# A change to a kernel

A Trainium2 kernel in Tile for eight cores. Each change is traced through the code before it is run; then its result is given, and at the end why.

## The reference

~~~python
import numpy as np
import jax
import jax.numpy as jnp
def _softmax(x, axis=-1):
    return jax.nn.softmax(x, axis=axis)
def _gelu(x):
    return jax.nn.gelu(x, approximate=True)
def _silu(x):
    return jax.nn.silu(x)
def _sigmoid(x):
    return jax.nn.sigmoid(x)
def _layernorm(x, axis=-1, eps=1e-05):
    m = jnp.mean(x, axis=axis, keepdims=True)
    v = jnp.var(x, axis=axis, keepdims=True)
    return (x - m) / jnp.sqrt(v + eps)
def _scatter_add(tgt, idx, src, axis=0):
    return tgt.at[idx].add(src)
def _segment_sum(src, seg, n):
    return jax.ops.segment_sum(src, seg, n)
kernel_name = 'mk_sandwich_d1_jaxref_r2_cc0a2e'
def setup_float32(seed: int=0):
    np.random.seed(seed)
    _w = jnp.asarray
    def _L0_attn_setup():
        import jax, jax.numpy as jnp
        import numpy as np
        B, S, D = (8, 1024, 512)
        key = jax.random.key(0)
        x = jax.random.normal(key, (B, S, D), dtype=jnp.float32)
        return {'x': x}
    _L0_attn_in = _L0_attn_setup()
    def _L0_ffn_setup():
        import jax, jax.numpy as jnp
        import numpy as np
        NUM_EXPERTS = 8
        TOP_K = 2
        D_MODEL = 512
        EXPERT_CAP = 256
        B, S = (4, 1024)
        key = jax.random.key(0)
        ks = jax.random.split(key, 4)
        scale = 1.0 / np.sqrt(D_MODEL)
        x = jax.random.normal(ks[0], (B, S, D_MODEL), dtype=jnp.float32)
        gate_w = jax.random.normal(ks[1], (D_MODEL, NUM_EXPERTS), dtype=jnp.float32) * scale
        w1 = jax.random.normal(ks[2], (NUM_EXPERTS, D_MODEL, EXPERT_CAP), dtype=jnp.float32) * scale
        b1 = jnp.zeros((NUM_EXPERTS, EXPERT_CAP), dtype=jnp.float32)
        w2 = jax.random.normal(ks[3], (NUM_EXPERTS, EXPERT_CAP, D_MODEL), dtype=jnp.float32) * (1.0 / np.sqrt(EXPERT_CAP))
        b2 = jnp.zeros((NUM_EXPERTS, D_MODEL), dtype=jnp.float32)
        return {'x': x, 'gate_w': gate_w, 'w1': w1, 'b1': b1, 'w2': w2, 'b2': b2}
    _L0_ffn_in = _L0_ffn_setup()
    _d = {'L0_attn_x': _L0_attn_in['x'], 'L0_ffn_gate_w': _L0_ffn_in['gate_w'], 'L0_ffn_w1': _L0_ffn_in['w1'], 'L0_ffn_b1': _L0_ffn_in['b1'], 'L0_ffn_w2': _L0_ffn_in['w2'], 'L0_ffn_b2': _L0_ffn_in['b2']}
    _x0 = _d['L0_attn_x']
    _d['L0_attn_x'] = jax.random.normal(jax.random.fold_in(jax.random.key(0), 1), (8, 1024, 512), dtype=_x0.dtype)
    del _x0
    return _d
def reference_float32(L0_attn_x, L0_ffn_gate_w, L0_ffn_w1, L0_ffn_b1, L0_ffn_w2, L0_ffn_b2):
    def _L0_attn_ref(x):
        import jax, jax.numpy as jnp
        import numpy as np
        B, S, D = (8, 1024, 512)
        scores = jnp.einsum('bid,bjd->bij', x, x)
        attn = jax.nn.softmax(scores, axis=1)
        context = jnp.einsum('bij,bjd->bid', attn, x)
        return context
    def _L0_ffn_ref(x, gate_w, w1, b1, w2, b2):
        import jax, jax.numpy as jnp
        import numpy as np
        NUM_EXPERTS = 8
        TOP_K = 2
        D_MODEL = 512
        EXPERT_CAP = 256
        B, S = (4, 1024)
        Bx, Sx, D = x.shape
        xt = x.reshape(-1, D)
        gates = jax.nn.softmax(xt @ gate_w, axis=-1)
        topk_g, topk_i = jax.lax.top_k(gates, TOP_K)
        tok_w = topk_g.sum(axis=-1)
        sel = (topk_i[:, :, None] == jnp.arange(NUM_EXPERTS)[None, None, :]).any(axis=1)
        h = jax.nn.gelu(jnp.einsum('nd,edh->enh', xt, w1) + b1[:, None, :], approximate=False)
        y = jnp.einsum('enh,ehd->end', h, w2) + b2[:, None, :]
        out = jnp.einsum('end,ne,n->nd', y, sel.astype(x.dtype), tok_w)
        return out.reshape(Bx, Sx, D)
    x = L0_attn_x
    x = x + _layernorm(_L0_attn_ref(_layernorm(x, axis=-1)), axis=-1)
    x = x + _layernorm(_L0_ffn_ref(_layernorm(x, axis=-1), L0_ffn_gate_w, L0_ffn_w1, L0_ffn_b1, L0_ffn_w2, L0_ffn_b2), axis=-1)
    return x
_drawn_inputs = setup_float32
def setup_float32(seed=0):
    import zlib
    import numpy as np
    out = dict(_drawn_inputs(seed))
    spreads = {'L0_ffn_b1': (0.0, 0.1), 'L0_ffn_b2': (0.0, 0.1)}
    factors = {}
    for name, (base, spread) in spreads.items():
        noise = np.random.default_rng([zlib.crc32(name.encode()), seed]).standard_normal(out[name].shape)
        drawn = base * np.exp(spread * noise) if base else spread * noise
        out[name] = jnp.asarray(drawn.astype(out[name].dtype))
    for name, factor in factors.items():
        out[name] = (out[name] * factor).astype(out[name].dtype)
    return out
def setup_inputs():
    return {k: jnp.asarray(v).astype(jnp.bfloat16) for k, v in setup_float32(0).items()}
def reference(**inputs):
    out = reference_float32(**{k: v.astype(jnp.float32) for k, v in inputs.items()})
    return jax.tree.map(lambda v: v.astype(jnp.bfloat16), out)
~~~

## The kernel

This version passes the check below.

~~~python
import contextlib
import concourse.bass as bass
from concourse import mybir
from concourse.libnrt import (
    PhysicalAddress,
    get_dma_mask_from_physical,
    logical_to_physical_core_id,
)
from concourse.masks import make_identity
ACT = mybir.ActivationFunctionType
ALU = mybir.AluOpType
AX = mybir.AxisListType
ET = mybir.EngineType
BF = mybir.dt.bfloat16
F32 = mybir.dt.float32
I32 = mybir.dt.int32
U32 = mybir.dt.uint32
EPS = 1e-5
NE = 8
D = 512
NT = 8
LIMIT = 128
def input_shard_spec():
    return {"L0_attn_x": (("core_a", "core_b", "hbm"), None, None)}
def kernel(tc, ins, outs):
    nc = tc.nc
    x, gw = ins["L0_attn_x"], ins["L0_ffn_gate_w"]
    w1, b1, w2, b2 = ins["L0_ffn_w1"], ins["L0_ffn_b1"], ins["L0_ffn_w2"], ins["L0_ffn_b2"]
    out = outs[0]
    V, A, G, T, S = nc.vector, nc.scalar, nc.gpsimd, nc.tensor, nc.sync
    groups = [[0, 1], [2, 3, 4], [5, 6, 7]]
    onchip = (0, 2)
    group_of = {i: n for n, g in enumerate(groups) for i in g}
    with (
        tc.tile_pool(name="const", bufs=1) as cp,
        tc.tile_pool(name="big", bufs=1) as bp,
        tc.tile_pool(name="work", bufs=3) as wp,
        tc.tile_pool(name="small", bufs=4) as sp,
        tc.tile_pool(name="dram", bufs=1, space=bass.MemoryType.DRAM) as dp,
        tc.psum_pool(name="ps1", bufs=1) as ps1,
        contextlib.ExitStack() as pools,
    ):
        recv = bp.tile([128, 7, NT, D], BF, name="recv")
        xs = bp.tile([128, NT, D], BF, name="xs")
        gws = cp.tile([128, 4, NE], BF, name="gws")
        b1s = cp.tile([128, NE, 2], BF, name="b1s")
        w1s = bp.tile([128, NE * 1024], BF, name="w1s")
        w2s = bp.tile([128, NE * 1024], BF, name="w2s")
        b2B = bp.tile([128, NE * D], BF, name="b2B")
        xg = [dp.tile([NE * 512, D], BF, name=f"xg{g}") for g in range(len(groups))]
        yg = [dp.tile([NE * 512, D], BF, name=f"yg{g}") for g in range(len(groups))]
        zt = cp.tile([128, D], BF, name="zt")
        G.memset(zt[:], 0.0)
        for t in range(NT):
            S.dma_start(out=xs[:, t, :], in_=x[0, t * 128:(t + 1) * 128, :])
        with nc.allow_non_contiguous_dma("small weights"):
            S.dma_start(out=gws[:], in_=gw.rearrange("(k p) e -> p k e", p=128))
            S.dma_start(out=b1s[:], in_=b1.rearrange("e (c p) -> p e c", p=128))
        x1 = bp.tile([128, NT, D], F32, name="x1")
        xT = x1[:, 0:4].rearrange("p a b -> p (a b)").bitcast(BF).rearrange("p (k t) -> p k t", k=4)
        for h in range(2):
            S.dma_start_transpose(out=xT[:, :, h * 512:(h + 1) * 512], in_=x[0, h * 512:(h + 1) * 512, :])
        def zero(g):
            S.dma_start(out=xg[g][0:1024, :].rearrange("(p r) d -> p r d", p=128),
                        in_=zt[:].unsqueeze(1).to_broadcast([128, 8, D]))
        for g in range(3):
            zero(g)
        for e in range(NE):
            S.dma_start(out=w1s[:, e * 1024:(e + 1) * 1024].rearrange("p (k h) -> p k h", k=4),
                        in_=w1[e].rearrange("(k p) h -> p k h", p=128))
        for e in range(NE):
            S.dma_start(out=w2s[:, e * 1024:(e + 1) * 1024].rearrange("p (c d) -> p c d", c=2),
                        in_=w2[e].rearrange("(c p) d -> p c d", p=128))
        S.dma_start(out=b2B[:], in_=b2[:, :].flatten().partition_broadcast(128))
        A.preload_act_table_set("natural_log_exp_and_others")
        eps = cp.tile([128, 1], F32, name="eps")
        G.memset(eps[:], EPS)
        ident = cp.tile([128, 128], BF, name="ident")
        make_identity(nc, ident[:])
        neg_half = cp.tile([128, 8], F32, name="neg_half")
        G.memset(neg_half[:], -0.5)
        ones_b = cp.tile([128, 128], BF, name="ones_b")
        G.memset(ones_b[:], 1.0)
        xnT = bp.tile([128, 4, 1024], BF, name="xnT")
        P = bp.tile([128, NT, 1024], BF, name="P")
        vhi = bp.tile([128, NT, D], BF, name="vhi")
        xth = xnT[:].rearrange("p k (a b) -> p (k a) b", a=2)
        ob = vhi
        mv0 = cp.tile([128, NT, 2], F32, name="mv0")
        r0 = cp.tile([128, NT], F32, name="r0")
        nb0 = cp.tile([128, NT], F32, name="nb0")
        xG = cp.tile([128, NT, NE], F32, name="xG")
        vG = cp.tile([128, NT, 2, NE], BF, name="vG")
        banks = [ps1.tile([128, 512], F32, name=f"bank{i}") for i in range(2)]
        turns = {"t": 0, "m": 0, "s": 0, "c": 0}
        def tp_turn(bank=None):
            turns["t"] += 1
            b = bank if bank is not None else turns["t"] % 2
            o = turns["t"] // 2 % 2 * 256 if bank is None else 0
            v = banks[b][:, o:o + 256]
            return v.bitcast(BF).rearrange("p (k c) -> p k c", k=4)
        def h_turn():
            turns["m"] += 1
            o = turns["m"] // 2 % 2 * 256
            return banks[turns["m"] % 2][:, o:o + 256].rearrange("p (a b) -> p a b", b=128)
        def m_turn(n, w, bank=None):
            if bank is not None:
                turns["c"] += 1
                o = 256 + turns["c"] % 8 * 32
                return banks[bank][:, o:o + n * w].rearrange("p (a b) -> p a b", b=w)
            turns["s"] += 1
            o = turns["s"] // 2 % 8 * 64
            return banks[turns["s"] % 2][:, o:o + n * w].rearrange("p (a b) -> p a b", b=w)
        upper = cp.tile([128, 128], BF, name="upper")
        G.affine_select(upper[:], ones_b[:], pattern=[[1, 128]], compare_op=ALU.is_gt, fill=0.0,
                        base=0, channel_multiplier=-1)
        iota8 = cp.tile([128, NE], F32, name="iota8")
        G.iota(iota8[:], pattern=[[1, NE]], base=0, channel_multiplier=0,
               allow_small_or_imprecise_dtypes=True)
        row = cp.tile([128, 1], F32, name="row")
        G.iota(row[:], pattern=[[1, 1]], base=-128, channel_multiplier=1, allow_small_or_imprecise_dtypes=True)
        b1f = cp.tile([128, NE * 2], F32, name="b1f")
        G.tensor_copy(b1f[:], b1s[:].rearrange("p e c -> p (e c)"))
        def stats(mv, src):
            st = sp.tile([128, 6], F32, name="st")
            V.bn_stats(st[:], src)
            V.bn_aggr(mv, st[:])
        def stats_pair(t0):
            p2 = slice(t0, t0 + 2)
            st = [sp.tile([128, 6], F32, name="st") for _ in range(2)]
            for q in range(2):
                V.bn_stats(st[q][:], xs[:, t0 + q, :])
            for q in range(2):
                V.bn_aggr(mv0[:, t0 + q, :], st[q][:])
            ve = sp.tile([128, 2], F32, name="ve")
            A.activation(ve[:], mv0[:, p2, 1], ACT.Ln, bias=eps[:])
            A.activation(r0[:, p2], ve[:], ACT.Exp, scale=-0.5)
        def norm_pair(t0):
            p2 = slice(t0, t0 + 2)
            V.scalar_tensor_tensor(nb0[:, p2], mv0[:, p2, 0], -1.0, r0[:, p2], ALU.mult, ALU.mult)
            xn = [wp.tile([128, D], BF, name="xn") for _ in range(2)]
            V.tensor_scalar(xn[0][:], xs[:, t0, :], mv0[:, t0, 0:1], r0[:, t0:t0 + 1], ALU.subtract, ALU.mult)
            A.activation(xn[1][:], xs[:, t0 + 1, :], ACT.Identity, bias=nb0[:, t0 + 1:t0 + 2],
                         scale=r0[:, t0 + 1:t0 + 2])
            for q in range(2):
                tp = tp_turn()
                for k in range(4):
                    T.transpose(tp[:, k, :], xn[q][:, k * 128:(k + 1) * 128], ident[:])
                A.copy(xnT[:, :, (t0 + q) * 128:(t0 + q + 1) * 128], tp)
        def spin(n):
            for _ in range(n):
                T.matmul(banks[1][:], lhsT=zt[:, 0:128], rhs=zt[:], start=True, stop=True)
        scores_pool = contextlib.ExitStack()
        ps2 = scores_pool.enter_context(tc.psum_pool(name="ps2", bufs=3))
        sc = {}
        def score(j, h):
            if h == 0:
                sc[j] = ps2.tile([128, 2, 512], F32, name="s"), sp.tile([128, 2], F32, name="mh")
            s = sc[j][0]
            for k in range(4):
                T.matmul(s[:, h, :], lhsT=xnT[:, k, j * 128:(j + 1) * 128],
                         rhs=xnT[:, k, h * 512:(h + 1) * 512], start=(k == 0), stop=(k == 3))
        def score_max(j, h):
            s, mh = sc[j][:2]
            V.reduce_max(mh[:, h:h + 1], s[:, h, :], axis=AX.X, negate=True)
        def gate_of_x(j):
            xgp = m_turn(2, NE)
            for k in range(4):
                T.matmul(xgp.rearrange("p a b -> p (a b)"), lhsT=xT[:, k, j * 128:(j + 1) * 128],
                         rhs=gcb[:, k].rearrange("p a b -> p (a b)"), start=(k == 0), stop=(k == 3))
            sc[j] += (xgp,)
        def prob(j):
            s, mh, xgp = sc[j]
            nm = sp.tile([128, 1], F32, name="nm")
            V.tensor_tensor(nm[:], mh[:, 0:1], mh[:, 1:2], ALU.min)
            sm = sp.tile([128, 1], F32, name="sm")
            A.activation(P[:, j, :], s[:].rearrange("p a b -> p (a b)"), ACT.Exp, bias=nm[:], accum_out=sm[:])
            V.tensor_copy(xG[:, j, :], xgp[:, 0])
            V.tensor_tensor(xG[:, j, :], xG[:, j, :], xgp[:, 1], ALU.add)
            sc[j] = sm
        def value(j):
            sm = sc[j]
            a = sp.tile([128, 1], F32, name="a")
            V.reciprocal(a[:], sm[:])
            V.tensor_mul(a[:], a[:], r0[:, j:j + 1])
            eng = G if j < 5 else V
            eng.tensor_scalar(vhi[:, j, :], xs[:, j, :], mv0[:, j, 0:1], a[:], ALU.subtract, ALU.mult)
            vg = sp.tile([128, NE], F32, name="vg")
            V.tensor_scalar(vg[:], xG[:, j, :], a[:], None, ALU.mult)
            V.tensor_copy(vG[:, j, 0, :], vg[:])
            V.tensor_tensor(vG[:, j, 1, :], vg[:], vG[:, j, 0, :], ALU.subtract)
        gm = cp.tile([128, NE], F32, name="gm")
        gc = cp.tile([128, 4, NE], F32, name="gc")
        gcb = cp.tile([128, 4, 2, NE], BF, name="gcb")
        def gate_weights():
            gmp = m_turn(1, NE)[:, 0]
            for k in range(4):
                T.matmul(gmp, lhsT=ones_b[:], rhs=gws[:, k, :], start=(k == 0), stop=(k == 3))
            V.tensor_scalar(gm[:], gmp, 1.0 / D, None, ALU.mult)
            V.tensor_tensor(gc[:], gws[:], gm[:].unsqueeze(1).to_broadcast([128, 4, NE]), ALU.subtract)
            V.tensor_copy(gcb[:, :, 0, :], gc[:])
            V.tensor_tensor(gcb[:, :, 1, :], gc[:], gcb[:, :, 0, :], ALU.subtract)
        with tc.manual_schedule(engines={ET.PE, ET.DVE, ET.Activation}):
            spin(10)
            stats_pair(0)
            stats_pair(2)
            norm_pair(0)
            stats_pair(4)
            norm_pair(2)
            spin(2)
            stats_pair(6)
            score(0, 0)
            norm_pair(4)
            score(1, 0)
            norm_pair(6)
            score(2, 0)
            gate_weights()
            score_max(0, 0)
            score_max(1, 0)
            for j in range(NT):
                if j > 2:
                    score(j, 0)
                score(j, 1)
                gate_of_x(j)
                if j > 1:
                    score_max(j, 0)
                score_max(j, 1)
                prob(j)
                if j:
                    value(j - 1)
            value(NT - 1)
        scores_pool.close()
        ps3 = pools.enter_context(tc.psum_pool(name="ps3", bufs=5))
        banks.append(pools.enter_context(tc.psum_pool(name="ps4", bufs=1)).tile([128, 512], F32, name="bank2"))
        nmx = cp.tile([128, NT], F32, name="nmx")
        V.tensor_scalar(nmx[:], mv0[:, :, 0], -1.0, None, ALU.mult)
        tws = cp.tile([128, NT], F32, name="tws")
        ew = cp.tile([128, NT], F32, name="ew")
        xslot = cp.tile([128, NT, 2], U32, name="xslot")
        pos = cp.tile([128, NT, 2], F32, name="pos")
        idf = cp.tile([128, NT, 2], F32, name="idf")
        past = cp.tile([128, NT, 2], F32, name="past")
        yslot = cp.tile([128, NT, 2], U32, name="yslot")
        selb = cp.tile([128, NT, NE], BF, name="selb")
        val = cp.tile([128, NT, NE], BF, name="val")
        oh = cp.tile([128, NT, 2, NE], BF, name="oh")
        mxs = cp.tile([128, NT, 8], F32, name="mxs")
        r2s = cp.tile([128, NT], F32, name="r2s")
        ctx = {}
        def context_mm(i0, j_outer=False, midway=None):
            c = [ps3.tile([128, D], F32, name="c") for _ in range(2)]
            m = m_turn(2, 2 * NE)
            def gate(q):
                sl = slice((i0 + q) * 128, (i0 + q + 1) * 128)
                for j in range(NT):
                    T.matmul(m[:, q, :], lhsT=P[:, j, sl], rhs=vG[:, j].rearrange("p a b -> p (a b)"),
                             start=(j == 0), stop=(j == NT - 1))
            def main(q, j):
                sl = slice((i0 + q) * 128, (i0 + q + 1) * 128)
                T.matmul(c[q][:], lhsT=P[:, j, sl], rhs=vhi[:, j, :], start=(j == 0), stop=(j == NT - 1))
            if j_outer:
                for j in range(NT):
                    main(0, j)
                    main(1, j)
                gate(0)
                gate(1)
            else:
                for q in range(2):
                    for j in range(NT):
                        main(q, j)
                    gate(q)
                    if q == 0 and midway:
                        midway()
            ctx[i0] = [c, m, sp.tile([128, 3], F32, name="vc")[:], sp.tile([128, 2], F32, name="rc"),
                       sp.tile([128, 2], F32, name="ss"), sp.tile([128, 2], F32, name="nbc")]
        def context_v(i0, q):
            c, m, vc, r, ss, nb = ctx[i0]
            if q == 0:
                sq = wp.tile([128, D], BF, name="sq", bufs=2)
                A.activation(sq[:], c[q][:], ACT.Square, scale=D ** -0.5, accum_out=vc[:, 0:1])
            else:
                stats(vc[:, 1:3], c[q][:])
        def rsqrt(out, v, scale, pool):
            if pool:
                G.tensor_scalar(v, v, scale, EPS, ALU.mult, ALU.add)
                G.tensor_tensor(out, v, neg_half[:, 0:2], ALU.pow)
            else:
                A.activation(v, v, ACT.Ln, bias=eps[:], scale=scale)
                A.activation(out, v, ACT.Exp, scale=-0.5)
        def warm():
            wt = sp.tile([128, 1], F32, name="wt", bufs=1)
            A.activation(wt[:], neg_half[:, 0:1], ACT.Gelu)
        def context_r(i0):
            c, m, vc, r, ss, nb = ctx[i0]
            rsqrt(r[:], vc[:, 0:3:2], 1.0, i0 == 6)
            if i0 == 6:
                mS = sp.tile([128, 2, 2 * NE], F32, name="mS", bufs=1)
                A.copy(mS[:], m)
                ctx[i0][1] = mS
        def context_x(i0):
            c, m, vc, r, ss, nb = ctx[i0]
            for q in range(2):
                i = i0 + q
                V.scalar_tensor_tensor(x1[:, i, :], c[q][:], r[:, q:q + 1], xs[:, i, :], ALU.mult, ALU.add)
                sq = wp.tile([128, D], BF, name="sq", bufs=2)
                A.activation(sq[:], x1[:, i, :], ACT.Square, bias=nmx[:, i:i + 1], accum_out=ss[:, q:q + 1])
        def context_r2(i0):
            c, m, vc, r, ss, nb = ctx[i0]
            p2 = slice(i0, i0 + 2)
            r2 = r2s[:, p2]
            rsqrt(r2, ss[:], 1.0 / D, i0 >= 4)
            eng = G if i0 >= 4 else V
            eng.tensor_tensor(nb[:], nmx[:, p2], r2, ALU.mult)
        def context_n(i0, qs=(0, 1)):
            nb = ctx[i0][5]
            for q in qs:
                A.activation(xth[:, i0 + q, :], x1[:, i0 + q, :], ACT.Identity, bias=nb[:, q:q + 1],
                             scale=r2s[:, i0 + q:i0 + q + 1])
        def context_g(i0):
            c, m, vc, r, ss, nb = ctx[i0]
            p2 = slice(i0, i0 + 2)
            lg = sp.tile([128, 2, NE], F32, name="lg")
            ix = sp.tile([128, 2, 8], U32, name="ix")
            for q in range(2):
                V.scalar_tensor_tensor(lg[:, q, :], m[:, q, 0:NE], r[:, q:q + 1], xG[:, i0 + q, :], ALU.mult, ALU.add)
            for q in range(2):
                V.scalar_tensor_tensor(lg[:, q, :], m[:, q, NE:], r[:, q:q + 1], lg[:, q, :], ALU.mult, ALU.add)
            for q in range(2):
                V.max(mxs[:, i0 + q, :], lg[:, q, :])
            for q in range(2):
                V.max_index(ix[:, q, :], mxs[:, i0 + q, :], lg[:, q, :])
            V.tensor_copy(idf[:, p2], ix[:, :, 0:2])
            G.tensor_scalar(past[:, p2], idf[:, p2], 256.0, 896.0 + 128 - LIMIT, ALU.mult, ALU.add)
            o = oh[:, p2]
            V.tensor_tensor(o.rearrange("p a b e -> p (a b) e"), iota8[:].unsqueeze(1).to_broadcast([128, 4, NE]),
                            idf[:, p2].rearrange("p a b -> p (a b)").unsqueeze(2).to_broadcast([128, 4, NE]),
                            ALU.is_equal)
            V.tensor_tensor(selb[:, p2, :], o[:, :, 0, :], o[:, :, 1, :], ALU.add)
        pres = {}
        def count_before(tiles):
            pre = m_turn(len(tiles), NE, 2)
            for q, i in enumerate(tiles):
                g = groups[group_of[i]]
                T.matmul(pre[:, q, :], lhsT=upper[:], rhs=selb[:, i, :], start=True, stop=(i == g[0]))
                for u in g[:g.index(i)]:
                    T.matmul(pre[:, q, :], lhsT=ones_b[:], rhs=selb[:, u, :], start=False, stop=(u == i - 1))
            pres[tiles[0]] = pre
        def slots(tiles):
            n, i0, pre = len(tiles), tiles[0], pres.pop(tiles[0])
            pt = slice(i0, i0 + n)
            V.scalar_tensor_tensor(val[:, pt], selb[:, pt], -128.0, pre, ALU.mult, ALU.add)
            pr = sp.tile([128, 2, 2, NE], F32, name="pr")
            for k in range(2):
                V.tensor_tensor(pr[:, 0:n, k, :], oh[:, pt, k, :], pre, ALU.mult)
            V.reduce_sum(pos[:, pt].rearrange("p a b -> p (a b)"),
                         pr[:, 0:n].rearrange("p a b e -> p (a b) e"), axis=AX.X)
            far = sp.tile([128, 2, 2], F32, name="far")
            V.scalar_tensor_tensor(far[:, 0:n], pos[:, pt], float(LIMIT), past[:, pt], ALU.is_ge, ALU.mult)
            near = sp.tile([128, 2, 2], F32, name="near")
            V.scalar_tensor_tensor(near[:, 0:n], idf[:, pt], 128.0, pos[:, pt], ALU.mult, ALU.add)
            V.tensor_add(xslot[:, pt], far[:, 0:n], near[:, 0:n])
            if any(group_of[i] not in onchip for i in tiles):
                G.tensor_scalar(yslot[:, pt], near[:, 0:n], 1023.0, None, ALU.min)
        scat = [[] for _ in groups]
        def scatter(i):
            gi = group_of[i]
            for k in range(2):
                ins_ = G.indirect_dma_start(
                    out=xg[gi][:, :], out_offset=bass.IndirectOffsetOnAxis(ap=xslot[:, i, k:k + 1], axis=0),
                    in_=xth[:, i, :], in_offset=None)
                for prev in scat[gi]:
                    tc.declare_no_dep(ins_.ins, prev.ins, reason="scatters write disjoint rows")
                scat[gi].append(ins_)
        dmx = cp.tile([128, NT, 8], F32, name="dmx")
        es = cp.tile([128, NT, 8], F32, name="es")
        def gate_probs(t0, t1):
            n = t1 - t0
            d = dmx[:, t0:t1]
            V.tensor_tensor(d, mxs[:, t0:t1], mxs[:, t0:t1, 0:1].to_broadcast([128, n, 8]), ALU.subtract)
            V.tensor_tensor(d, d, r2s[:, t0:t1].unsqueeze(2).to_broadcast([128, n, 8]), ALU.mult)
            A.activation(d, d, ACT.Tanh, scale=0.5)
            e = es[:, t0:t1]
            V.tensor_scalar(e, d, -1.0, 1.0, ALU.mult, ALU.add)
            V.reciprocal(e, e)
            V.scalar_tensor_tensor(e, d, 1.0, e, ALU.add, ALU.mult)
        def token_weights(t0, t1):
            se = sp.tile([128, NT], F32, name="se", bufs=1)
            V.reduce_sum(se[:, t0:t1], es[:, t0:t1], axis=AX.X)
            V.tensor_add(tws[:, t0:t1], es[:, t0:t1, 0], es[:, t0:t1, 1])
            V.reciprocal(tws[:, t0:t1], tws[:, t0:t1])
            V.tensor_mul(tws[:, t0:t1], tws[:, t0:t1], se[:, t0:t1])
            V.scalar_tensor_tensor(ew[:, t0:t1], tws[:, t0:t1], EPS, tws[:, t0:t1], ALU.mult, ALU.mult)
        state = {}
        xbs = {}
        yall = bp.tile([128, NE, D], BF, name="yall")
        ys = [yall, xs, yall]
        Pt = P[:].rearrange("p a b -> p (a b)")
        Q = 4
        xs0 = bp.tile([128, 2 * Q * D], BF, name="xs0")
        xst = [xs0[:], Pt[:, 0:2 * Q * D], Pt[:, 2 * Q * D:4 * Q * D]]
        def fetch(gi, h):
            xb = xst[gi][:, h * Q * D:(h + 1) * Q * D].rearrange("p (k t) -> p k t", k=4)
            S.dma_start_transpose(out=xb, in_=xg[gi][h * 512:(h + 1) * 512, :])
            for q in range(Q):
                xbs[gi, h * Q + q] = xb[:, :, q * 128:(q + 1) * 128]
        def stage_h(gi, b):
            xb = xbs.pop((gi, b))
            h = h_turn()
            for c2 in range(2):
                for k in range(4):
                    o = b * 1024 + k * 256 + c2 * 128
                    T.matmul(h[:, c2, :], lhsT=w1s[:, o:o + 128], rhs=xb[:, k, :], start=(k == 0), stop=(k == 3))
            hT = wp.tile([128, 2, 128], BF, name="hT", bufs=4)
            for c2 in range(2):
                A.activation(hT[:, c2, :], h[:, c2, :], ACT.Gelu, bias=b1f[:, b * 2 + c2:b * 2 + c2 + 1])
            state[gi, b] = hT
        def stage_y(gi, b):
            hT = state.pop((gi, b))
            y = ps3.tile([128, D], F32, name="c")
            ysb = ys[gi][:, b, :]
            for c2 in range(2):
                o = b * 1024 + c2 * 512
                T.matmul(y[:], lhsT=hT[:, c2, :], rhs=w2s[:, o:o + 512], start=(c2 == 0), stop=(c2 == 1))
            V.tensor_tensor(ysb, y[:], b2B[:, b * 512:(b + 1) * 512], ALU.add)
        def store(gi, h):
            S.dma_start(out=yg[gi][h * 512:(h + 1) * 512, :].rearrange("(q p) d -> p q d", p=128),
                        in_=ys[gi][:, h * 4:h * 4 + 4, :])
        selT = {}
        def select(i):
            bs = wp.tile([128, NE, 128], BF, name="bs", bufs=2)
            for h in range(2):
                bc = ps3.tile([128, 4, 128], F32, name="c")
                for e in range(4):
                    T.matmul(bc[:, e, :], lhsT=val[:, i, h * 4 + e:h * 4 + e + 1].to_broadcast([128, 128]),
                             rhs=ident[:], start=True, stop=True)
                A.copy(bs[:, h * 4:h * 4 + 4, :], bc[:])
            st = wp.tile([128, NE, 128], BF, name="selT")
            V.tensor_scalar(st[:], bs[:], row[:], None, ALU.is_equal)
            selT[i] = st
        def combine_pe(i, finish=True):
            st = selT.pop(i)
            f = ps3.tile([128, D], F32, name="c")
            for e in range(NE):
                T.matmul(f[:], lhsT=st[:, e, :], rhs=yall[:, e, :], start=(e == 0), stop=(e == NE - 1))
            if finish:
                finish_a(i, f[:])
            return f[:]
        over = []
        def count_all():
            cnt = m_turn(len(groups), NE, 2)
            for n, g in enumerate(groups):
                for u in g:
                    T.matmul(cnt[:, n, :], lhsT=ones_b[:], rhs=selb[:, u, :], start=(u == g[0]), stop=(u == g[-1]))
            over.append(cnt)
        def load_counts():
            cnt = over.pop()
            top = sp.tile([128, 1], F32, name="top", bufs=1)
            V.reduce_max(top[:], cnt, axis=AX.XY)
            ti = cp.tile([128, 1], I32, name="topi")
            V.tensor_copy(ti[:], top[:])
            over.append(ti)
        def load_all():
            _, vals = nc.values_load_multi_w_load_instructions(
                over[0][0:1, 0:1], engines=[ET.PE, ET.Activation, ET.DVE, ET.Pool, ET.SP], min_val=0, max_val=1024,
                skip_runtime_bounds_check_because="a count of at most 384")
            over.append(vals[0])
        def mend(*tiles):
            with tc.If(over[1] > LIMIT):
                for i in tiles:
                    dense_ffn(i)
        def dense_ffn(i):
            lo = banks[2][:, 0:256]
            hi = banks[2][:, 256:512]
            tp = lo.bitcast(BF).rearrange("p (k c) -> p k c", k=4)
            xd = xs0[:, 0:512].rearrange("p (k c) -> p k c", k=4)
            hd = xs0[:, 512:768].rearrange("p (k c) -> p k c", k=2)
            facc = xs0[:, 1024:2048].bitcast(F32)
            sf = sp.tile([128, NE], F32, name="sf", bufs=1)
            for k in range(4):
                T.transpose(tp[:, k, :], xth[:, i, k * 128:(k + 1) * 128], ident[:])
            V.tensor_copy(xd, tp)
            V.tensor_copy(sf[:], selb[:, i, :])
            V.memset(facc, 0.0)
            with tc.For_i(0, NE, 1) as e:
                h = lo.rearrange("p (a b) -> p a b", b=128)
                for c2 in range(2):
                    for k in range(4):
                        T.matmul(h[:, c2, :], lhsT=w1s[:, bass.ds(e * 1024 + (k * 256 + c2 * 128), 128)],
                                 rhs=xd[:, k, :], start=(k == 0), stop=(k == 3))
                for c2 in range(2):
                    A.activation(hd[:, c2, :], h[:, c2, :], ACT.Gelu, bias=b1f[:, bass.ds(e * 2 + c2, 1)])
                T.matmul(hi[:, 0:128], lhsT=selb[:, i, bass.ds(e, 1)].to_broadcast([128, 128]), rhs=ident[:],
                         start=True, stop=True)
                V.tensor_tensor(hd, hd, hi[:, 0:128].unsqueeze(1).to_broadcast([128, 2, 128]), ALU.mult)
                for q in range(2):
                    for c2 in range(2):
                        T.matmul(hi, lhsT=hd[:, c2, :], rhs=w2s[:, bass.ds(e * 1024 + (c2 * 512 + q * 256), 256)],
                                 start=(c2 == 0), stop=(c2 == 1))
                    V.tensor_tensor(facc[:, q * 256:(q + 1) * 256], facc[:, q * 256:(q + 1) * 256], hi, ALU.add)
                V.scalar_tensor_tensor(facc, b2B[:, bass.ds(e * D, D)], sf[:, bass.ds(e, 1)], facc, ALU.mult, ALU.add)
            finish_a(i, facc)
            finish_g(i, xs0[:, 2048:3072].bitcast(F32))
            finish_o(i)
        fin = {}
        def finish_a(i, f):
            mv = sp.tile([128, 2], F32, name="mvf")
            stats(mv[:], f)
            rr = sp.tile([128, 1], F32, name="rr")
            G.tensor_tensor(rr[:], mv[:, 1:2], ew[:, i:i + 1], ALU.add)
            G.tensor_tensor(rr[:], rr[:], neg_half[:, 0:1], ALU.pow)
            fin[i] = f, mv, rr
        def finish_g(i, g=None):
            f, mv, rr = fin[i]
            cc = sp.tile([128, 1], F32, name="cc")
            V.scalar_tensor_tensor(cc[:], mv[:, 0:1], -1.0, rr[:], ALU.mult, ALU.mult)
            if g is None:
                g = wp.tile([128, D], F32, name="g", bufs=2)[:]
            A.activation(g, f, ACT.Identity, bias=cc[:], scale=rr[:])
            fin[i] = g
        def finish_o(i):
            V.tensor_tensor(ob[:, i, :], fin.pop(i), x1[:, i, :], ALU.add)
        gathered = {}
        def gather(i):
            gi = group_of[i]
            ys = []
            for k in range(2):
                yk = wp.tile([128, D], BF, name=f"y{k}")
                G.indirect_dma_start(
                    out=yk[:], out_offset=None, in_=yg[gi][:, :],
                    in_offset=bass.IndirectOffsetOnAxis(ap=yslot[:, i, k:k + 1], axis=0))
                ys.append(yk)
            gathered[i] = ys
        def combine(i):
            ys = gathered.pop(i)
            f = wp.tile([128, D], BF, name="f", bufs=2)
            V.tensor_add(f[:], ys[0][:], ys[1][:])
            finish_a(i, f[:])
        started = []
        def root_of(arm):
            rank = arm.logical % 8
            return rank, logical_to_physical_core_id(arm.logical - rank, arm.node_id_4, trn_type="TRN2")
        def enter():
            cc = stack.enter_context(
                tc.collective(replica_groups=[list(range(8))], shared_outs=[recv[:]], sems=NT))
            started.append(cc)
        def send(tiles):
            cc = started[0]
            for arm in tc.SwitchCoreId([ET.Pool], n=128):
                rank, root = root_of(arm)
                if rank == 0 and len(started) == 1:
                    cc.wait_entry_barrier(synchronizes=[recv[:]])
                elif rank:
                    pa = PhysicalAddress.from_phys(root, node_id=arm.node_id_4)
                    for t in tiles:
                        cc.remote_dma(recv[:, rank - 1, t, :], ob[:, t, :], remote_sem=cc.sems[t],
                                      pid=pa.pnc, routing_id=pa.rid,
                                      dma_engine_mask=get_dma_mask_from_physical(arm.pa.phys, root))
            started.append(1)
        def collect(tiles):
            cc = started[0]
            for arm in tc.SwitchCoreId([ET.Pool, ET.SP], n=128):
                rank, root = root_of(arm)
                if rank == 0:
                    inc = 0
                    for r in range(1, 8):
                        ph = logical_to_physical_core_id(arm.logical + r, arm.node_id_4, trn_type="TRN2")
                        inc += bin(get_dma_mask_from_physical(ph, root)).count("1")
                    for t in tiles:
                        S.dma_start(out=out[0, t * 128:(t + 1) * 128, :], in_=ob[:, t, :])
                        cc.wait_inc(cc.sems[t], inc, acquire=[recv[:, :, t, :]])
                        S.dma_start(
                            out=out[1:8, t * 128:(t + 1) * 128, :].rearrange("r p d -> p r d"),
                            in_=recv[:, :, t, :])
        items = [(g, b) for g in range(len(groups)) for b in range(NE)]
        N = len(items)
        def do(*calls):
            return [(lambda f=f, a=a: f(*a)) for f, *a in calls]
        hooks = {0: do((context_n, 4, (1,)), (scatter, 4)),
                 1: do((context_x, 6), (context_r2, 6), (scatter, 5), (fetch, 1, 0), (fetch, 1, 1), (context_g, 6)),
                 2: do((context_n, 6, (0,))),
                 3: do((count_before, [6, 7]), (count_all,), (slots, [6, 7]), (load_counts,), (context_n, 6, (1,)),
                       (scatter, 6), (scatter, 7)),
                 4: do((select, 0)),
                 5: do((select, 1), (fetch, 2, 0), (fetch, 2, 1)),
                 7: do((gate_probs, 0, 8), (token_weights, 0, 8)),
                 10: do((load_all,),),
                 11: do((combine_pe, 0)),
                 12: do((finish_g, 0)),
                 13: do((store, 1, 0), (finish_o, 0), (mend, 0), (enter,), (send, [0])),
                 17: do((store, 1, 1), (combine_pe, 1), (collect, [0])),
                 18: do((finish_g, 1), (gather, 2), (gather, 3), (gather, 4)),
                 19: do((finish_o, 1), (mend, 1), (send, [1]), (collect, [1])),
                 20: do((select, 5)),
                 21: do((select, 6)),
                 22: do((combine, 2), (select, 7)),
                 23: do((finish_g, 2)),
                 N: do((finish_o, 2))}
        with contextlib.ExitStack() as stack:
            stack.enter_context(tc.manual_schedule(engines={ET.PE, ET.Pool, ET.SP, ET.DVE, ET.Activation}))
            context_mm(0, True)
            context_v(0, 0)
            context_v(0, 1)
            context_r(0)
            context_x(0)
            context_g(0)
            context_r2(0)
            context_mm(2)
            context_v(2, 0)
            context_n(0)
            context_v(2, 1)
            count_before([0, 1])
            slots([0, 1])
            scatter(0)
            scatter(1)
            fetch(0, 0)
            fetch(0, 1)
            context_r(2)
            context_x(2)
            context_g(2)
            context_r2(2)
            context_mm(4)
            context_v(4, 0)
            context_n(2)
            context_v(4, 1)
            count_before([2, 3])
            slots([2, 3])
            scatter(2)
            scatter(3)
            context_r(4)
            warm()
            context_x(4)
            context_g(4)
            context_mm(6)
            context_r2(4)
            context_v(6, 0)
            context_v(6, 1)
            context_r(6)
            context_n(4, (0,))
            count_before([4, 5])
            slots([4, 5])
            for n in range(N + 2):
                if n < N:
                    stage_h(*items[n])
                if n >= 2:
                    stage_y(*items[n - 2])
                for h in hooks.get(n, ()):
                    h()
            f5, f6, f7 = [combine_pe(i, False) for i in (5, 6, 7)]
            mend(2)
            send([2])
            collect([2])
            combine(3)
            finish_g(3)
            combine(4)
            finish_o(3)
            mend(3)
            send([3])
            collect([3])
            finish_g(4)
            finish_a(5, f5)
            finish_o(4)
            mend(4)
            send([4])
            collect([4])
            finish_g(5)
            finish_a(6, f6)
            finish_o(5)
            mend(5)
            send([5])
            collect([5])
            finish_g(6)
            finish_a(7, f7)
            finish_o(6)
            finish_g(7)
            finish_o(7)
            mend(6, 7)
            send([6])
            send([7])
            for i in (6, 7):
                collect([i])
~~~

## The check

Each version is built for the chip and then run in the instruction-level simulator with its race detector on. The run must end, and the outputs must be finite and agree with the reference within bounds. A version can fail by a data race, a semaphore race, a deadlock, NaN or inf, wrong values, a read of memory that it has not written, or a refusal by the build. The simulator fills memory that was never written with NaN and refuses most reads of bytes that still belong to an earlier tile. Tile gives a tile its slot at its first write; tiles of one tag take their slots in the order in which the code first writes them, while other ready work may be reordered; a deadlock over slots is found when the kernel is built.

## Change 1, to the kernel above

~~~diff
--- before.py
+++ after.py
@@ -137,11 +137,16 @@
             A.activation(r0[:, p2], ve[:], ACT.Exp, scale=-0.5)
         def norm_pair(t0):
             p2 = slice(t0, t0 + 2)
-            V.scalar_tensor_tensor(nb0[:, p2], mv0[:, p2, 0], -1.0, r0[:, p2], ALU.mult, ALU.mult)
+            if t0 < 4:
+                V.scalar_tensor_tensor(nb0[:, p2], mv0[:, p2, 0], -1.0, r0[:, p2], ALU.mult, ALU.mult)
             xn = [wp.tile([128, D], BF, name="xn") for _ in range(2)]
             V.tensor_scalar(xn[0][:], xs[:, t0, :], mv0[:, t0, 0:1], r0[:, t0:t0 + 1], ALU.subtract, ALU.mult)
-            A.activation(xn[1][:], xs[:, t0 + 1, :], ACT.Identity, bias=nb0[:, t0 + 1:t0 + 2],
-                         scale=r0[:, t0 + 1:t0 + 2])
+            if t0 < 4:
+                A.activation(xn[1][:], xs[:, t0 + 1, :], ACT.Identity, bias=nb0[:, t0 + 1:t0 + 2],
+                             scale=r0[:, t0 + 1:t0 + 2])
+            else:
+                V.tensor_scalar(xn[1][:], xs[:, t0 + 1, :], mv0[:, t0 + 1, 0:1], r0[:, t0 + 1:t0 + 2],
+                                ALU.subtract, ALU.mult)
             for q in range(2):
                 tp = tp_turn()
                 for k in range(4):
@@ -192,30 +197,33 @@
         gm = cp.tile([128, NE], F32, name="gm")
         gc = cp.tile([128, 4, NE], F32, name="gc")
         gcb = cp.tile([128, 4, 2, NE], BF, name="gcb")
-        def gate_weights():
-            gmp = m_turn(1, NE)[:, 0]
+        gmp = m_turn(1, NE)[:, 0]
+        def gate_mean():
             for k in range(4):
                 T.matmul(gmp, lhsT=ones_b[:], rhs=gws[:, k, :], start=(k == 0), stop=(k == 3))
+        def gate_weights():
             V.tensor_scalar(gm[:], gmp, 1.0 / D, None, ALU.mult)
             V.tensor_tensor(gc[:], gws[:], gm[:].unsqueeze(1).to_broadcast([128, 4, NE]), ALU.subtract)
             V.tensor_copy(gcb[:, :, 0, :], gc[:])
             V.tensor_tensor(gcb[:, :, 1, :], gc[:], gcb[:, :, 0, :], ALU.subtract)
         with tc.manual_schedule(engines={ET.PE, ET.DVE, ET.Activation}):
-            spin(10)
+            spin(9)
             stats_pair(0)
             stats_pair(2)
             norm_pair(0)
             stats_pair(4)
+            spin(2)
             norm_pair(2)
             spin(2)
             stats_pair(6)
+            gate_mean()
             score(0, 0)
             norm_pair(4)
             score(1, 0)
             norm_pair(6)
-            score(2, 0)
             gate_weights()
             score_max(0, 0)
+            score(2, 0)
             score_max(1, 0)
             for j in range(NT):
                 if j > 2:
@@ -226,8 +234,9 @@
                     score_max(j, 0)
                 score_max(j, 1)
                 prob(j)
-                if j:
-                    value(j - 1)
+                if j > 1:
+                    value(j - 2)
+            value(NT - 2)
             value(NT - 1)
         scores_pool.close()
         ps3 = pools.enter_context(tc.psum_pool(name="ps3", bufs=5))
~~~

### Trace

1. Hunks in order.
 - `norm_pair`: for `t0` 4 and 6 the `nb0` write is dropped, and `xn[1]` (tag "xn", 3 slots) comes from the Vector engine instead of the Scalar engine.
 - `gate_weights` is split. `gmp = m_turn(1, NE)[:, 0]` is taken at definition, `gate_mean()` holds the four matmuls, and `gate_weights()` holds the reads.
 - Schedule: `spin(9)` replaces `spin(10)`, a new `spin(2)` precedes `norm_pair(2)`, `gate_mean()` precedes `score(0, 0)`, and `score(2, 0)` moves behind `score_max(0, 0)`.
 - Main loop: `value` lags by two, touching tags "sm", "a", "vg" and buffers `vhi`, `vG`.

2. `norm_pair` operands. The new `V.tensor_scalar(xn[1][:], xs[:, t0 + 1, :], mv0[:, t0 + 1, 0:1], r0[:, t0 + 1:t0 + 2], ...)` reads bf16 SBUF and two fp32 `[128,1]` scalars. The Trainium skill says that two such scalars must share a dtype; both are F32. `stats_pair(4)` and `stats_pair(6)` write `mv0[:, 4..7]` and `r0[:, 4..7]` before the matching `norm_pair`. The formula (x − mean)·r equals the old r·x + (−mean·r).

3. Is `nb0` read unwritten? Its only reader is the `t0 < 4` branch, for columns 1 and 3. `nb0[:, 0:2]` and `nb0[:, 2:4]` are written just above in the same calls. Columns 4 to 7 have neither writer nor reader.

4. Where does `gmp` lie? `m_turn` with no bank does `turns["s"] += 1`, so s = 1. The offset is 1 // 2 % 8 * 64 = 0 and the bank is 1 % 2 = 1. So `gmp` is `banks[1][:, 0:8]` in fp32. No other `m_turn` caller runs before, so `gate_of_x(0)` still gets s = 2 (bank 0, offset 64). The address is the one the old code had; what changed is the time of the matmuls.

5. Who else writes `banks[1]` between the new `gate_mean()` and `gate_weights()`? Between them in program order stand `score(0, 0)`, `norm_pair(4)`, `score(1, 0)` and `norm_pair(6)`. The scores write `ps2` tiles, not `banks`. The `norm_pair` calls each take two `tp_turn()`.

6. `tp_turn` by hand, with b = t % 2 and o = t // 2 % 2 * 256:
 - `norm_pair(0)`: t = 1 gives bank 1, offset 0; t = 2 gives bank 0, offset 256.
 - `norm_pair(2)`: t = 3 gives bank 1, offset 256; t = 4 gives bank 0, offset 0.
 - `norm_pair(4)`: t = 5 gives bank 1, 5 // 2 = 2, 2 % 2 = 0, offset 0; t = 6 gives bank 0, offset 256.
 - `norm_pair(6)`: t = 7 gives bank 1, offset 256; t = 8 gives bank 0, offset 0.
 So t = 5 lands on `banks[1][:, 0:256]`, which contains `gmp`'s columns 0 to 7.

7. Do the transposes really cover those columns? The view is `v.bitcast(BF).rearrange("p (k c) -> p k c", k=4)`: 512 bf16 elements, all 1024 bytes. `T.transpose(tp[:, 0, :], ...)` fills the first 256 bytes of each partition, and `gmp` is the first 32 bytes. The Trainium skill says a 2-byte PE transpose never accumulates and overwrites. The column sums are lost.

8. Could `gate_weights` read before the overwrite? PE, DVE and Activation are under `manual_schedule` in the written order, and `V.tensor_scalar(gm[:], gmp, 1.0 / D, ...)` is written after `norm_pair(4)` and `norm_pair(6)`. Tile's dependency tracking orders that read behind the most recent traced writer of those bytes, the t = 5 transpose. Before the change the matmuls came after both pairs, so the same region was fresh. Accesses are therefore ordered and no race arises; the ordered value is the wrong one.

9. What does `gm` hold? Partition p, column e gets an fp32 whose top half is the bf16 of element 2e+1, that is `xn` of token 512 + 2e + 1 at dimension p, times 1/512. This is finite and written, and the bank tile is the same tile, so neither the NaN fill nor the stale-tile check fires. Its size is about 1/512, while the true mean of 512 gate weights of deviation 1/sqrt(512) is also about 1/512. Yet it is unrelated to the mean and varies by partition.

10. Is the damage visible in the output? `gc = gws - gm` feeds `gcb`, the operand of `gate_of_x`. The centring exists so that raw x gives the logits of the mean-free x. With junk, each `xG` is off by about 0.044 from the missing centring and 0.044 from the junk term, about 0.06 against logits of deviation near 1. `vG` takes the same error through `xG`, so the attention path does not cancel it. The second and third of eight logits differ by about 0.4 on average, so several per cent of tokens, nearer one in ten, swap an expert. For such a token the layer-normed FFN term, of size one, changes on the order of itself. The bounds are not printed, but the hi/lo split of `gcb` shows that routing is meant to be far finer.

11. Spins: the extra `spin(2)` writes all of `banks[1]` after the t = 1 transpose. `A.copy(xnT..., tp)` reads that tile earlier in program order, so Tile makes the matmul wait. The later `spin(2)` stands likewise behind the t = 3 copy, and before `gate_mean`.

12. `score(2, 0)` moved: three "s" slots hold j = 0, 1, 2, first written in that order; `score(3, 0)` follows `prob(0)`. `score_max(0, 0)` needs only `score(0, 0)`. No cycle.

13. `value` lag: at `prob(j)` the live "sm" tiles are j, j−1, j−2, three of four slots. The calls cover 0 to 5 in the loop, then 6 and 7, so each of the eight `vhi` and `vG` rows is written before `context_mm(0, True)`.

14. Weighing: only step 6 faults, and it holds on every schedule because Tile enforces the program order. Build, termination and race checks show nothing in the printed lines. The forecast is finite, wrong routing logits and an output that misses the reference. The remaining doubt is how loose the bounds are.

Verdict before the run: it gives wrong values (chance of passing: 5 in 100).

### Result

The version gave wrong values.

~~~text
AssertionError: relative error 1.181239e-01 > 2e-2
assert 0.11812392210282392 < 0.02
~~~

## Trying a fix

Steps 5 to 8 of the trace already found this fault. The relative error 1.181239e-01 against the bound 2e-2 follows from `gm` being read out of `banks[1][:, 0:8]` after the t = 5 transpose of `norm_pair(4)` replaced the sums there. A repair can read them before that.

~~~diff
--- before.py
+++ after.py
@@ -202,6 +202,6 @@
             for k in range(4):
                 T.matmul(gmp, lhsT=ones_b[:], rhs=gws[:, k, :], start=(k == 0), stop=(k == 3))
+            V.tensor_scalar(gm[:], gmp, 1.0 / D, None, ALU.mult)
         def gate_weights():
-            V.tensor_scalar(gm[:], gmp, 1.0 / D, None, ALU.mult)
             V.tensor_tensor(gc[:], gws[:], gm[:].unsqueeze(1).to_broadcast([128, 4, NE]), ALU.subtract)
             V.tensor_copy(gcb[:, :, 0, :], gc[:])
~~~

The read of `gmp` now stands directly behind its four matmuls, so the t = 5 transpose waits for it and `gm` keeps the true mean. The read waits only for earlier PE work, so no cycle arises. No tile or PSUM byte is added, and `gate_weights()` uses only SBUF. The other moves kept their slot counts when recounted. The remaining risk is a second numeric fault that the large error hid. Chance of passing: 95 in 100.

The patched version passed the check.

The pass confirms that the early read cures the fault; the patched version was not run on a chip. All of change 1's moves stay, except that `gm` is now computed with `gate_mean()`. On the Vector engine, the work of `norm_pair(4)` now stands behind a read that waits for the four matmuls. Calling `gate_mean()` after `norm_pair(6)` would also mend it but lose the early matmuls. The patch was run only with the whole change.

## Why change 1 failed

The rule that decides the case is in two parts. The rotation in `tp_turn` and `m_turn` hands out bytes with no regard to whether an earlier holder has been read, and the Trainium skill's rule on 2-byte PE transposes makes the second use a plain overwrite. In the original kernel the matmuls stood inside `gate_weights()`, after both pairs, with no transpose before the read. A chip would be harmed too, since the overwrite is in program order.

The trace in hindsight. The forecast before the run of change 1 was right. Step 6 decided it, with steps 7 and 8 showing that the t = 5 transpose covers `gmp` and comes before its read. The result settles the doubt left in step 14 about how loose the bounds are: they were missed by about a factor of six. The share of swapped tokens in step 10 is an estimate that no run measured.

To carry over. When a change puts more work between a write and its last read in a kernel that hands out regions of a buffer by rotating counters, work out which bytes every write between the two covers, whichever counter gave them out, and compare them with the bytes still to be read. Dependency tracking orders such an overwrite but does not prevent it.
